# A change to a kernel

A Trainium2 kernel in raw Bass. Each change is traced through the code before it is run; then its result is given, and at the end why.

## The inputs

The reference program's inputs, by name, type and shape:

~~~text
x: float32 [16, 512, 128]
adj: float32 [512, 512]
L0_gnn_alpha_train: float32 [512]
L0_gnn_w: float32 [128, 128]
L0_gnn_d: float32 [128]
L0_gnn_fc_in_w: float32 [128, 128]
L0_gnn_fc_in_b: float32 [128]
L0_ffn_router_w: float32 [8, 128]
L0_ffn_w1: float32 [8, 128, 128]
L0_ffn_b1: float32 [8, 128]
L0_ffn_w2: float32 [8, 128, 128]
L0_ffn_b2: float32 [8, 128]
~~~

## The kernel

This version passes the check below. Parts that the changes do not touch are left out, as marked.

~~~python
import concourse.bass as bass
from concourse import mybir
from contextlib import ExitStack
from math import comb as binomial
FP32 = mybir.dt.float32
F32R = mybir.dt.float32r
I32 = mybir.dt.int32
ALU = mybir.AluOpType
ACT = mybir.ActivationFunctionType
AX = mybir.AxisListType
P = 128
STEPS = 8
DT = 1.0 / STEPS
EPS = 1e-5
BABY = 3
LAG = 4
LOW_DVE = (0, 3, 4, 8, 15)
RING = 5
def build(nc, x, adj, alpha, w, d, fc_w, fc_b, router_w, w1, b1, w2, b2, comb_rows, out):
    B, N, D = x.shape
    E = router_w.shape[0]
    NT = N // P
    GB = 2
    GROUPS = B // GB
    T = NT * GB
    ITEMS = GB * E
    W = GB * D
    C = 2 * E
    V = 5 * E
    K = STEPS + 1
    assert D == P and K == BABY * BABY and N == 512
    ctx = ExitStack()
    with ctx:
        def sb(name, shape, dt=FP32):
            return ctx.enter_context(nc.sbuf_tensor(name, shape, dt))
        def sem(name):
            return ctx.enter_context(nc.semaphore(name))
        ident = sb("ident", [P, P])
        ident_dt = sb("ident_dt", [P, P])
        alpha_rows = sb("alpha_rows", [NT, P])
        rows = sb("rows", [E + 2 + E, P])
        cols = sb("cols", [P, NT + E + 2 + E])
        A_COL, B1_COL, D_COL, FB_COL, RT_COL = 0, NT, NT + E, NT + E + 1, NT + E + 2
        node = sb("node", [P, 6, NT])
        ones = sb("ones", [P, P], F32R)
        dclip = sb("dclip", [P, 1])
        w_raw = sb("w_raw", [P, 2, P])
        wT = sb("wT", [P, 2, P])
        LT = sb("LT", [P, BABY, 2, NT, N], F32R)
        M = sb("M", [P, 2, BABY, BABY, D], F32R)
        bias = sb("bias", [P, NT, BABY, D])
        w1s = sb("w1s", [P, 2, E, D], F32R)
        w2s = sb("w2s", [P, 2, E, D], F32R)
        b2s = sb("b2s", [GB * V, GB, D], F32R)
        rts = sb("rts", [P, C], F32R)
        rank_i = sb("rank_i", [P, T, E], I32)
        rank = sb("rank", [P, T, E])
        nhalf = sb("nhalf", [P, T])
        xn = sb("xn", [P, NT, GB, D])
        xg = sb("xg", [P, NT, GB, D])
        x0 = sb("x0", [P, NT, GB, D])
        x0s = sb("x0s", [P, 2, NT, GB, D], F32R)
        GT = sb("GT", [P, GB, BABY, 2, N], F32R)
        y1s = GT[:, 1].rearrange("p i s n -> p (i s n)")[:, 0:2 * T * D] \
            .rearrange("p (s t b c) -> p s t b c", s=2, t=NT, b=GB)
        Q = sb("Q", [P, BABY, NT, GB, D])
        y1 = Q[:, 2]
        x1 = Q[:, 0]
        w12_raw = Q[:, 0:2].rearrange("p k t b c -> p k (t b) c")
        Rp = Q[:, 2].rearrange("p t b c -> p (t b) c")
        scr = sb("scr", [P, 2, K, D])
        SK = scr[:, 0]
        crep = scr[:, 1]
        z = scr[:, 0, 0:T, :].rearrange("p (t b) c -> p t b c", b=GB)
        res = scr[:, 1, 0:T, :].rearrange("p (t b) c -> p t b c", b=GB)
        bn = sb("bn", [P, 2, T, 6])
        mv = sb("mv", [P, 2, 3, T])
        ve = sb("ve", [P, 2, T])
        rstd = sb("rstd", [P, 2, T])
        zT = sb("zT", [P, 2, GB, N], F32R)
        zT_next = sb("zT_next", [P, 2, N], F32R)
        rt = sb("rt", [P, 6, T, E])
        rm = sb("rm", [P, 10, T])
        cc = sb("cc", [P, T, 5, E])
        combT = sb("combT", [GB * V, N], F32R)
        comb_out = sb("comb_out", [GB * V, N])
        work = sb("work", [P, 5, N])
        hid = work[:, 0:2]
        scaled = work[:, 2:5]
        Lnat = work[:, 0:4]
        scs = sb("scs", [P, RING, 2, N], F32R)
        Lns = scs[:, 0:NT, :, :].rearrange("p r s n -> p s r n")
        y2s = scs[:, 0:NT].rearrange("p r s n -> p (r s n)")[:, 0:2 * T * D] \
            .rearrange("p (s t b c) -> p s t b c", s=2, t=NT, b=GB)
        yT = sb("yT", [P, N])
        outs = sb("outs", [P, GB, NT, D])
        b2_raw = yT[0:GB * V, :].rearrange("p (s b c) -> p s b c", s=2, c=D)
        b2_high = outs[0:GB * V, 0, 0:GB, :]
        v2_diag = outs[:, 1]
        def rep(i):
            if i % E < 6:
                return GT[:, i // E].rearrange("p i s n -> p (i s) n")[:, i % E, :].bitcast(FP32)
            return Q[:, 1 + i // E].rearrange("p t b c -> p (t b c)").rearrange("p (r n) -> p r n", n=N)[:, i % E - 6, :]
        bank = [ctx.enter_context(nc.psum_tensor(f"bank{i}", [P, 512], FP32)) for i in range(8)]
        rows_in, alpha_in, w_in, fc_in, w12_in, b2_in = (
            sem(n) for n in ("rows_in", "alpha_in", "w_in", "fc_in", "w12_in", "b2_in"))
        adj_in = [sem(f"adj_in{t}") for t in range(NT)]
        adj_scaled = sem("adj_scaled")
        pool_const, pool_own = sem("pool_const"), sem("pool_own")
        rows_t, w_t, cols_ready, sig_exp = sem("rows_t"), sem("w_t"), sem("cols_ready"), sem("sig_exp")
        node_ready = sem("node_ready")
        set_own = sem("set_own")
        lnat_ready, lnat_hi, lnat_lo = sem("lnat_ready"), sem("lnat_hi"), sem("lnat_lo")
        wt_ready, weff_mm = sem("wt_ready"), sem("weff_mm")
        pow_mm, pow_ready = sem("pow_mm"), sem("pow_ready")
        lt_mm, lt_hi, lt_lo = sem("lt_mm"), sem("lt_hi"), sem("lt_lo")
        fr_mm, crep_mm, crep_ready = sem("fr_mm"), sem("crep_mm"), sem("crep_ready")
        m_sum, m_hi, m_lo = sem("m_sum"), sem("m_hi"), sem("m_lo")
        ones_ready, v2_mm, v2_read = sem("ones_ready"), sem("v2_mm"), sem("v2_read")
        wsp_hi, wsp_lo = sem("wsp_hi"), sem("wsp_lo")
        small_ready, b2_zero = sem("small_ready"), sem("b2_zero")
        x_in = [sem(f"x_in{b}") for b in range(GB)]
        xg_copied = sem("xg_copied")
        ln_own = [sem("ln1_own"), sem("ln2_own")]
        ln_ve = [sem("ln1_ve"), sem("ln2_ve")]
        ln_rstd = [sem("ln1_rstd"), sem("ln2_rstd")]
        x0_ready = sem("x0_ready")
        x0_hi, x0_lo = sem("x0_hi"), sem("x0_lo")
        x0t_mm, x0t_hi, x0t_lo = sem("x0t_mm"), sem("x0t_hi"), sem("x0t_lo")
        gt_mm, gt_hi, gt_lo = sem("gt_mm"), sem("gt_hi"), sem("gt_lo")
        q_mm, q_ready = sem("q_mm"), sem("q_ready")
        y2_hi, y2_lo = sem("y2_hi"), sem("y2_lo")
        y1_mm, y1_add = sem("y1_mm"), sem("y1_add")
        y1_hi, y1_lo = sem("y1_hi"), sem("y1_lo")
        xq_ready = sem("xq_ready")
        h8_mm, x1_add = sem("h8_mm"), sem("x1_add")
        z_ready, res_ready = sem("z_ready"), sem("res_ready")
        zt_mm, zt_hi, zt_lo = sem("zt_mm"), sem("zt_hi"), sem("zt_lo")
        zt_moved = sem("zt_moved")
        lg_mm, rt_own, rt_pre, rt_exp, comb_ready = (sem(n) for n in ("lg_mm", "rt_own", "rt_pre", "rt_exp", "comb_ready"))
        ct_mm, ct_copied, ct_high = sem("ct_mm"), sem("ct_copied"), sem("ct_high")
        comb_stored = sem("comb_stored")
        rep_in = [sem(f"rep_in{k}") for k in range(5)]
        up_mm, gelu_done, sc_ready = sem("up_mm"), sem("gelu_done"), sem("sc_ready")
        sc_hi, down_mm = sem("sc_hi"), sem("down_mm")
        sc_lo_pool, sc_lo_dve = sem("sc_lo_pool"), sem("sc_lo_dve")
        yt_copied, ot_mm = sem("yt_copied"), sem("ot_mm")
        out_add = sem("out_add")
        out_stored = sem("out_stored")
        LN_OWN = T + 2
        RT_OWN = 23
        GT_BANK = [2, 3, 0, 1]
        Y1_BANK = [2, 3, 0, 1]
        H8_BANK = [4, 5, 6, 7]
        REP_ITEMS = [0, 2, 6, 8, 14]
        Z_ITEM = 11
        UP_BANK, SUM_BANK = [4, 5, 6], [0, 1]
        X0_BANK, X0_SETUP = [0, 5], [6, 7]
        CREP_BANK, FR_BANK, V2_BANK = [1, 2, 3], [2, 0, 7], 2
        ZT_BANK, OT_BANK, LG_BANK, CT_BANK = [7, 3], [2, 6], 7, 7
        x_v = x.rearrange("(g b) (t p) c -> g b p t c", b=GB, p=P)
        out_v = out.rearrange("(g b) (t p) c -> g b p t c", b=GB, p=P)
        def of_group(v, g, b):
            return v[bass.ds(g, 1), b, :, :, :].rearrange("o p t c -> p (o t) c")
        def q_tile(i):
            return (i // 2) % GB, 2 * (i // 4) + i % 2
        def zt_part(s, b):
            return zT_next[:, s, :] if b == GB - 1 else zT[:, s, b, :]
        def wait_low(engine, h, i):
            by_dve = sum(k <= i for k in LOW_DVE)
            if i in LOW_DVE:
                engine.wait_ge(sc_lo_dve, len(LOW_DVE) * h + by_dve)
            else:
                engine.wait_ge(sc_lo_pool, (ITEMS - len(LOW_DVE)) * h + i + 1 - by_dve)
        block = ctx.enter_context(nc.Block())
        @block.sync
        def _(sp):
# ... lines 178 to 180 left out
            def load_x(g):
                for b in range(GB):
                    sp.dma_start(xn[:, :, b, :], of_group(x_v, g, b)).then_inc(x_in[b], 16)
            def next_x(g):
                sp.wait_ge(x0_ready, g)
                sp.wait_ge(xg_copied, g)
                load_x(g)
            def store(h):
                for b in range(GB):
                    sp.wait_ge(out_add, 1 + GB * h + b + 1)
                    sp.dma_start(of_group(out_v, h, b), outs[:, b, :, :]).then_inc(out_stored, 16)
            load_x(0)
            for t in range(NT):
                sp.dma_start(Lnat[:, t, :], adj[t * P:(t + 1) * P, :]).then_inc(adj_in[t], 16)
            sp.dma_start(w_raw[:, 0, :], w).then_inc(w_in, 16)
            for k, src in ((D_COL, d), (FB_COL, fc_b)):
                sp.dma_start(rows[k - NT:k - NT + 1, :], src.rearrange("(o p) -> o p", o=1)).then_inc(rows_in, 16)
            for k, src in ((B1_COL, b1), (RT_COL, router_w)):
                sp.dma_start(rows[k - NT:k - NT + E, :], src).then_inc(rows_in, 16)
            sp.dma_start(w_raw[:, 1, :], fc_w).then_inc(fc_in, 16)
            sp.dma_start(w12_raw[:, 0], w1.rearrange("e c f -> c e f")).then_inc(w12_in, 16)
            sp.dma_start(w12_raw[:, 1], w2.rearrange("e f c -> f e c")).then_inc(w12_in, 16)
# ... lines 203 to 207 left out
            def replicate(h, k, count, b, e):
                first = rep(b * E + e)
                dst = bass.AP(first.tensor, first.offset, [list(first.ap[0]), [N, count], [1, N]])
                src = comb_rows[bass.ds(h, 1), b, e:e + count, :].rearrange("o e n -> (o e) n").partition_broadcast(P)
                sp.dma_start(dst, src).then_inc(rep_in[k], 16)
            def expert_weights(h, g=None):
                sp.wait_ge(ct_copied, h + 1)
                for b in range(GB):
                    sp.dma_start(comb_rows[bass.ds(h, 1), b, :, :].rearrange("o e n -> (o e) n"),
                                 comb_out[b * V + 4 * E:(b + 1) * V, :]).then_inc(comb_stored, 16)
                if g is not None:
                    sp.wait_ge(q_ready, T * g + T)
                else:
                    sp.wait_ge(sc_ready, ITEMS * h)
                sp.wait_ge(comb_stored, 32 * h + 32)
                replicate(h, 0, 2, 0, 0)
                replicate(h, 1, 4, 0, 2)
                if g is not None:
                    sp.wait_ge(y1_add, NT * g + NT)
                replicate(h, 2, 2, 0, 6)
                if g is not None:
                    sp.wait_ge(h8_mm, NT * g + NT)
                replicate(h, 3, 6, 1, 0)
# ... lines 231 to 244 left out
        def _(pool):
            nc.gpsimd.memset(ident[:, :], 0.0).then_inc(pool_own, 1)
            pool.wait_ge(pool_own, 1)
            nc.gpsimd.affine_select(out=ident[:, :], in_=ident[:, :], compare_op=ALU.not_equal, fill=1.0,
                                    base=0, pattern=[[-1, P]], channel_multiplier=1).then_inc(pool_const, 1)
            nc.gpsimd.iota(rank_i[:, :, :], pattern=[[0, T], [-1, E]], base=E, channel_multiplier=0)
# ... lines 251 to 254 left out
            def inverse_root(n, g):
                pool.wait_ge(ln_ve[n], g + 1)
                nc.gpsimd.tensor_tensor(rstd[:, n, :], ve[:, n, :], nhalf[:, :], ALU.pow).then_inc(ln_rstd[n], 1)
            def low_x0(g):
                for b in range(GB):
                    pool.wait_ge(x0_hi, GB * g + b + 1)
                    nc.gpsimd.tensor_tensor(x0s[:, 1, :, b], x0[:, :, b], x0s[:, 0, :, b].bitcast(FP32),
                                            ALU.subtract).then_inc(x0_lo, 1)
            def item_low(h, i):
                pool.wait_ge(sc_hi, ITEMS * h + i + 1)
                nc.gpsimd.tensor_tensor(scs[:, i % RING, 1, :], scaled[:, i % 3, :],
                                        scs[:, i % RING, 0, :].bitcast(FP32), ALU.subtract).then_inc(sc_lo_pool, 1)
            def residual(h):
                pool.wait_ge(z_ready, h + 1)
                pool.wait_ge(out_add, 1 + GB * h)
                nc.gpsimd.tensor_tensor(res, x1, z, ALU.add).then_inc(res_ready, 1)
# ... lines 271 to 277 left out
            def iteration(g, first=False, final=False):
# ... lines 279 to 287 left out
                if first:
                    inverse_root(1, g)
                else:
                    for i in range(ITEMS):
                        if i not in LOW_DVE:
                            item_low(g - 1, i)
# ... lines 294 to 299 left out
            residual(GROUPS - 1)
            for i in range(ITEMS):
                if i not in LOW_DVE:
                    item_low(GROUPS - 1, i)
        @block.scalar
        def _(act):
            def high(dst, src):
                return nc.scalar.activation(dst, src, ACT.Copy)
            act.wait_ge(cols_ready, 1)
            nc.scalar.activation(node[:, 0, :], cols[:, A_COL:A_COL + NT], ACT.Exp, scale=-1.0).then_inc(sig_exp, 1)
            def high_x0(g):
                act.wait_ge(x0_ready, g + 1)
                for b in range(GB):
                    high(x0s[:, 0, :, b], x0[:, :, b]).then_inc(x0_hi, 1)
            def copy_x(g):
                act.wait_ge(x0_ready, g + 1)
                if not (isinstance(g, int) and g == 0):
                    act.wait_ge(xq_ready, g)
                high(xg[:, :, :, :], xn[:, :, :, :]).then_inc(xg_copied, 1)
            def high_x0t(g, banks=X0_BANK):
                for b in range(GB):
                    act.wait_ge(x0t_mm, GB * g + b + 1)
                    high(GT[:, b, 0, 0, :], bank[banks[b]][:, :]).then_inc(x0t_hi, 1)
            def high_gt(g, k, turn):
                act.wait_ge(gt_mm, 2 * GB * g + turn + 1)
                high(GT[:, k // 2, 1 + k % 2, 0, :], bank[GT_BANK[k]][:, :]).then_inc(gt_hi, 1)
            def high_lt(k, tiles=range(NT)):
                for a in tiles:
                    act.wait_ge(lt_mm, NT * k + a + 1)
                    high(LT[:, k, 0, a, :], bank[4 + a][:, :]).then_inc(lt_hi, 1)
# ... lines 330 to 349 left out
            act.wait_ge(m_sum, BABY)
            high(M[:, 0], SK.rearrange("p (j i) c -> p j i c", i=BABY)).then_inc(m_hi, 1)
            high_lt(2)
            def copy_sum(h, b):
                act.wait_ge(down_mm, ITEMS * h + E * (b + 1))
                if b:
                    act.wait_ge(ot_mm, GB * h + b)
                high(yT[:, :], bank[SUM_BANK[b]][:, :]).then_inc(yt_copied, 1)
            def high_z(g, b):
                act.wait_ge(zt_mm, GB * g + b + 1)
                high(zt_part(0, b), bank[ZT_BANK[b]][:, :]).then_inc(zt_hi, 1)
            def route_exp(h):
                act.wait_ge(rt_pre, h + 1)
                nc.scalar.activation(rt[:, 1], rt[:, 0], ACT.Exp).then_inc(rt_exp, 1)
            def move_zt(h):
                act.wait_ge(zt_lo, GB * h + GB)
                high(zT[:, :, GB - 1, :], zT_next[:, :, :]).then_inc(zt_moved, 1)
            def copy_comb(h):
                act.wait_ge(ct_mm, h + 1)
                if not (isinstance(h, int) and h == 0):
                    act.wait_ge(comb_stored, 32 * h)
                high(comb_out[:, :], bank[CT_BANK][0:GB * V, :]).then_inc(ct_copied, 1)
                high(combT[:, :], bank[CT_BANK][0:GB * V, :]).then_inc(ct_high, 1)
            def item_high(h, i):
                act.wait_ge(sc_ready, ITEMS * h + i + 1)
                if i >= RING:
                    act.wait_ge(down_mm, ITEMS * h + i - RING + 1)
                high(scs[:, i % RING, 0, :], scaled[:, i % 3, :]).then_inc(sc_hi, 1)
            def experts(h, g=None, more=False):
                for i in range(ITEMS):
                    act.wait_ge(up_mm, ITEMS * h + i + 1)
                    if i >= 2:
                        act.wait_ge(sc_ready, ITEMS * h + i - 1)
                    e = i % E
                    nc.scalar.activation(hid[:, i % 2, :], bank[UP_BANK[i % 3]][:, :], ACT.Gelu,
                                         bias=cols[:, B1_COL + e:B1_COL + e + 1]).then_inc(gelu_done, 1)
                    if i >= 1:
                        item_high(h, i - 1)
                    if i == Z_ITEM + 1 and g is not None:
                        high_z(g, 0)
                    if i == Z_ITEM + 2:
                        if g is not None:
                            high_z(g, 1)
                        copy_sum(h, 0)
                item_high(h, ITEMS - 1)
                if g is not None:
                    route_exp(g)
                if more:
                    high_x0t(g + 1)
                copy_sum(h, 1)
            def iteration(g, first=False, final=False):
# ... lines 401 to 415 left out
                if first:
# ... lines 417 to 422 left out
                    route_exp(g)
                else:
                    experts(g - 1, g, not final)
                    if not final:
# ... lines 427 to 436 left out
        def _(dve):
            v = nc.vector
            def low(dst, src, hi):
                return v.tensor_tensor(dst, src, hi.bitcast(FP32), ALU.subtract)
            def ln_stats(n, g, src, t):
                v.bn_stats(bn[:, n, t, :], src[:, t // GB, t % GB, :]).then_inc(ln_own[n], 1)
            def ln_var(n, g):
# ... lines 444 to 448 left out
                dve.wait_ge(ln_own[n], LN_OWN * g + T + 1)
                v.tensor_tensor(mv[:, n, 1, :], mv[:, n, 1, :], mv[:, n, 1, :], ALU.mult)
                v.tensor_scalar(mv[:, n, 0, :], mv[:, n, 0, :], 0.5, None, ALU.mult)
                v.tensor_scalar(mv[:, n, 2, :], mv[:, n, 2, :], 1.0 / D, EPS, ALU.mult, ALU.add).then_inc(ln_own[n], 1)
                dve.wait_ge(ln_own[n], LN_OWN * g + T + 2)
                v.scalar_tensor_tensor(out=ve[:, n, :], in0=mv[:, n, 1, :], scalar=0.25, in1=mv[:, n, 2, :],
                                       op0=ALU.mult, op1=ALU.add).then_inc(ln_ve[n], 1)
            def ln_scale(n, dst, src, t):
                return v.tensor_scalar(dst[:, t // GB, t % GB, :], src[:, t // GB, t % GB, :],
                                       mv[:, n, 0, t:t + 1], rstd[:, n, t:t + 1], ALU.subtract, ALU.mult)
            def norm_x_stats(g, b):
                dve.wait_ge(x_in[b], 16 * g + 16)
                for t in range(NT):
                    ln_stats(0, g, xn, t * GB + b)
            def norm_x_scale(g, part, parts):
                if part == 0:
                    dve.wait_ge(ln_rstd[0], g + 1)
                for t in range(T * part // parts, T * (part + 1) // parts):
                    last = ln_scale(0, x0, xn, t)
                if part == parts - 1:
                    last.then_inc(x0_ready, 1)
            own = [0]
            def step(ins):
                own[0] += 1
                ins.then_inc(set_own, 1)
                dve.wait_ge(set_own, own[0])
            def low_lt(k, tiles=range(NT)):
                for a in tiles:
                    dve.wait_ge(lt_hi, NT * k + a + 1)
                    low(LT[:, k, 1, a, :], bank[4 + a][:, :], LT[:, k, 0, a, :]).then_inc(lt_lo, 1)
            def low_x0t(g, b, banks=X0_BANK):
                dve.wait_ge(x0t_hi, GB * g + b + 1)
                low(GT[:, b, 0, 1, :], bank[banks[b]][:, :], GT[:, b, 0, 0, :]).then_inc(x0t_lo, 1)
            def low_gt(g, k, turn):
                dve.wait_ge(gt_hi, 2 * GB * g + turn + 1)
                low(GT[:, k // 2, 1 + k % 2, 1, :], bank[GT_BANK[k]][:, :],
                    GT[:, k // 2, 1 + k % 2, 0, :]).then_inc(gt_lo, 1)
            def power_out(n, first, count, src):
                dve.wait_ge(pow_mm, n)
                v.tensor_copy(Rp[:, first - 1:first - 1 + count, :],
                              src[:, 0:count * P].rearrange("p (k c) -> p k c", c=P)).then_inc(pow_ready, 1)
            dve.wait_ge(rows_t, 1)
            v.tensor_copy(cols[:, 0:NT], bank[0][:, 0:NT]).then_inc(cols_ready, 1)
            dve.wait_ge(sig_exp, 1)
            step(v.tensor_scalar(node[:, 1, :], node[:, 0, :], 1.0, None, ALU.add))
            step(v.reciprocal(node[:, 2, :], node[:, 1, :]))
            v.tensor_scalar(node[:, 3, :], node[:, 2, :], DT * 0.5, None, ALU.mult).then_inc(node_ready, 1)
            step(v.tensor_scalar(node[:, 0, :], node[:, 2, :], -DT * 0.5, 1.0 - DT, ALU.mult, ALU.add))
            for b in range(GB):
                norm_x_stats(0, b)
            ln_var(0, 0)
            dve.wait_ge(pool_const, 1)
            def diagonal(t):
                dve.wait_ge(adj_scaled, t + 1)
                diag = Lnat[:, t, t * P:(t + 1) * P]
                v.scalar_tensor_tensor(out=diag, in0=ident[:, :], scalar=node[:, 0, t:t + 1],
                                       in1=diag, op0=ALU.mult, op1=ALU.add).then_inc(lnat_ready, 1)
            for t in range(NT):
                diagonal(t)
            norm_x_scale(0, 0, 1)
            low_lt(0, [0])
            for b in range(GB):
                dve.wait_ge(x0_hi, b + 1)
                low(x0s[:, 1, :, b], x0[:, :, b], x0s[:, 0, :, b]).then_inc(x0_lo, 1)
                low_lt(0, [b + 1])
            low_lt(0, range(GB + 1, NT))
            dve.wait_ge(rows_t, 2)
            dve.wait_ge(w_t, 1)
            v.tensor_copy(cols[:, NT:], bank[1][:, 2 * P:2 * P + E + 2 + E]).then_inc(cols_ready, 1)
            dve.wait_ge(cols_ready, 2)
            step(v.tensor_scalar(dclip[:, :], cols[:, D_COL:D_COL + 1], 0.0, 1.0, ALU.max, ALU.min))
            v.tensor_copy(wT[:, 0, :], bank[1][:, 0:P])
            v.tensor_scalar(wT[:, 1, :], bank[1][:, 0:P], dclip[:, :], None, ALU.mult).then_inc(wt_ready, 1)
            v.tensor_scalar(ident_dt[:, :], ident[:, :], DT, None, ALU.mult)
            v.tensor_scalar(ones[:, :], ident[:, :], 0.0, 1.0, ALU.mult, ALU.add).then_inc(ones_ready, 1)
            dve.wait_ge(weff_mm, 1)
            v.tensor_scalar(Rp[:, 0, :], bank[1][:, P:2 * P], DT, None, ALU.mult).then_inc(pow_ready, 1)
            low_gt(0, 0, 0)
            low_gt(0, 2, 1)
            power_out(1, 2, 1, bank[3])
            for b in range(GB):
                low_x0t(0, b, X0_SETUP)
            step(v.tensor_reduce(node[:, 4, :], Lnat, AX.X, ALU.add))
            power_out(2, 3, 2, bank[3])
            low_lt(1, [0])
            power_out(3, 5, 4, bank[1])
            def sum_powers(i):
                for k in range(STEPS - i):
                    last = v.scalar_tensor_tensor(out=SK[:, k, :], in0=Rp[:, i - 1, :], scalar=DT * binomial(k + i, i),
                                                  in1=ident_dt[:, :] if i == 1 else SK[:, k, :],
                                                  op0=ALU.mult, op1=ALU.add)
                step(last)
            dve.wait_ge(pow_ready, 4)
            sum_powers(1)
            low_lt(1, [1])
            sum_powers(2)
            low_lt(1, [2])
            for c in range(BABY):
                dve.wait_ge(crep_mm, c + 1)
                for r in range(BABY):
                    k = STEPS - (BABY * c + r)
                    last = v.tensor_scalar(crep[:, k, :], bank[CREP_BANK[c]][:, r * D:(r + 1) * D],
                                           float(binomial(STEPS, k)), None, ALU.mult)
                last.then_inc(crep_ready, 1)
            sum_powers(3)
            low_lt(1, [3])
            for i in range(4, STEPS):
                sum_powers(i)
            step(v.tensor_copy(rts[:, 0:E], cols[:, RT_COL:RT_COL + E]))
            low(rts[:, E:C], cols[:, RT_COL:RT_COL + E], rts[:, 0:E])
            dve.wait_ge(b2_in, 16 * 4 * GB)
            step(v.tensor_copy(b2_high.bitcast(F32R), b2_raw[:, 1]))
            step(v.tensor_tensor(b2_high, b2_raw[:, 1], b2_high, ALU.subtract))
            step(v.tensor_copy(b2s[:, :, :], b2_raw[:, 0]))
            v.tensor_tensor(b2s[:, :, :], b2s[:, :, :].bitcast(FP32), b2_high, ALU.add).then_inc(small_ready, 1)
            for c in range(BABY):
                dve.wait_ge(fr_mm, c + 1)
                for r in range(BABY):
                    k = STEPS - (BABY * c + r)
                    src = bank[FR_BANK[c]][:, r * D:(r + 1) * D]
                    if k == STEPS:
                        last = v.tensor_copy(SK[:, k, :], src)
                    else:
                        last = v.scalar_tensor_tensor(out=SK[:, k, :], in0=src, scalar=float(binomial(STEPS, k)),
                                                      in1=ident_dt[:, :] if k == STEPS - 1 else SK[:, k, :],
                                                      op0=ALU.mult, op1=ALU.add)
                last.then_inc(m_sum, 1)
                if c > 0:
                    low_gt(0, 2 * c - 1, 1 + c)
            dve.wait_ge(m_hi, 1)
            low(M[:, 1], SK.rearrange("p (j i) c -> p j i c", i=BABY), M[:, 0]).then_inc(m_lo, 1)
            low_lt(2, [0])
            def bias_term(i):
                cj = crep.rearrange("p (j i) c -> p j i c", i=BABY)
                for t in range(NT):
                    last = v.scalar_tensor_tensor(out=bias[:, t], in0=cj[:, :, i, :], scalar=node[:, 3 + i, t:t + 1],
                                                  in1=cj[:, :, 0, :] if i == 1 else bias[:, t],
                                                  op0=ALU.mult, op1=ALU.add)
                step(last)
            dve.wait_ge(crep_ready, BABY)
            bias_term(1)
            dve.wait_ge(v2_mm, 1)
            v.tensor_tensor(v2_diag, bank[V2_BANK][:, :].rearrange("p (t c) -> p t c", c=P),
                            ident[:, :].unsqueeze(1).to_broadcast([P, NT, P]), ALU.mult).then_inc(v2_read, 1)
            dve.wait_ge(v2_read, 1)
            step(v.tensor_reduce(node[:, 5, :], v2_diag, AX.X, ALU.add))
            bias_term(2)
            low_lt(2, range(1, NT))
            def route(h):
                def per_token(k):
                    return rm[:, k, :].unsqueeze(2).to_broadcast([P, T, E])
                def twice(a):
                    return a.unsqueeze(2).to_broadcast([P, T, 2, E])
                def largest(prob, k):
                    return [
                        lambda: v.tensor_reduce(rm[:, k, :], prob, AX.X, ALU.max),
                        lambda: v.tensor_tensor(rt[:, 5], prob, per_token(k), ALU.is_equal),
                        lambda: v.tensor_tensor(rt[:, 5], rt[:, 5], rank[:, :, :], ALU.mult),
                        lambda: v.tensor_reduce(rm[:, 9, :], rt[:, 5], AX.X, ALU.max),
                    ]
                lg = bank[LG_BANK][:, 0:T * C].rearrange("p (t s e) -> p t e s", s=2, e=E)
                before_exp = [
                    lambda: v.tensor_reduce(rt[:, 2], lg, AX.X, ALU.add),
                    lambda: v.tensor_reduce(rm[:, 0, :], rt[:, 2], AX.X, ALU.max),
                ]
                after_exp = [
                    lambda: v.tensor_reduce(rm[:, 1, :], rt[:, 1], AX.X, ALU.add),
                    lambda: v.reciprocal(rm[:, 2, :], rm[:, 1, :]),
                    lambda: v.tensor_tensor(rt[:, 0], rt[:, 1], per_token(2), ALU.mult),
                    *largest(rt[:, 0], 3),
                    lambda: v.tensor_tensor(rt[:, 3], rt[:, 5], per_token(9), ALU.is_equal),
                    lambda: v.scalar_tensor_tensor(out=rt[:, 2], in0=rt[:, 3], scalar=-2.0, in1=rt[:, 0],
                                                   op0=ALU.mult, op1=ALU.add),
                    *largest(rt[:, 2], 4),
                    lambda: v.tensor_tensor(rt[:, 4], rt[:, 5], per_token(9), ALU.is_equal),
                    lambda: v.tensor_tensor(rt[:, 3], rt[:, 3], rt[:, 4], ALU.add),
                    lambda: v.tensor_tensor(rm[:, 5, :], rm[:, 3, :], rm[:, 4, :], ALU.add),
                    lambda: v.tensor_scalar(rm[:, 6, :], rm[:, 5, :], 1e-12, None, ALU.max),
                    lambda: v.reciprocal(rm[:, 7, :], rm[:, 6, :]),
                    lambda: v.tensor_tensor(rt[:, 5], rt[:, 3], rt[:, 0], ALU.mult),
                    lambda: v.tensor_tensor(rt[:, 4], rt[:, 5], per_token(7), ALU.mult),
                    lambda: v.tensor_copy(cc[:, :, 0:4:2, :].bitcast(F32R), twice(rt[:, 4])),
                ]
                assert len(before_exp) + len(after_exp) == RT_OWN, len(before_exp) + len(after_exp)
                def step(n):
                    (before_exp + after_exp)[n]().then_inc(rt_own, 1)
                    dve.wait_ge(rt_own, RT_OWN * h + n + 1)
                def start():
                    dve.wait_ge(lg_mm, h + 1)
                    for n in range(len(before_exp)):
                        step(n)
                    v.tensor_tensor(rt[:, 0], rt[:, 2], per_token(0), ALU.subtract).then_inc(rt_pre, 1)
                def go_on(part, parts=4):
                    if part == 0:
                        dve.wait_ge(rt_exp, h + 1)
                    n, m = len(before_exp), len(after_exp)
                    for k in range(n + m * part // parts, n + m * (part + 1) // parts):
                        step(k)
                    if part == parts - 1:
                        v.tensor_copy(cc[:, :, 4, :], rt[:, 4])
                        v.tensor_tensor(cc[:, :, 1:4:2, :], twice(rt[:, 4]), cc[:, :, 0:4:2, :],
                                        ALU.subtract).then_inc(comb_ready, 1)
                return start, go_on
            def low_z(g, b):
                dve.wait_ge(zt_hi, GB * g + b + 1)
                low(zt_part(1, b), bank[ZT_BANK[b]][:, :], zt_part(0, b)).then_inc(zt_lo, 1)
            def add_out(h, b):
                dve.wait_ge(ot_mm, GB * h + b + 1)
                dve.wait_ge(res_ready, h + 1)
                dve.wait_ge(out_stored, 1 + 32 * h)
                v.tensor_tensor(outs[:, b, :, :], bank[OT_BANK[b]][:, :].rearrange("p (t c) -> p t c", c=D),
                                res[:, :, b, :], ALU.add).then_inc(out_add, 1)
            def scale_item(h, i):
                dve.wait_ge(gelu_done, ITEMS * h + i + 1)
                if i in REP_ITEMS:
                    dve.wait_ge(rep_in[REP_ITEMS.index(i)], 16 * h + 16)
                if i >= 3:
                    wait_low(dve, h, i - 3)
                v.tensor_tensor(scaled[:, i % 3, :], hid[:, i % 2, :], rep(i),
                                ALU.mult).then_inc(sc_ready, 1)
            def item_low(h, i):
                dve.wait_ge(sc_hi, ITEMS * h + i + 1)
                low(scs[:, i % RING, 1, :], scaled[:, i % 3, :], scs[:, i % RING, 0, :]).then_inc(sc_lo_dve, 1)
            def norm_x1(g, part):
                if part in (1, 2):
# ... lines 674 to 679 left out
                elif 6 <= part < 9:
# ... lines 681 to 684 left out
                    if part == 8:
                        last.then_inc(z_ready, 1)
            def experts(h, g=None, more=False):
                for i in range(ITEMS):
                    scale_item(h, i)
                    if i - 1 in LOW_DVE:
                        item_low(h, i - 1)
                    if g is not None:
                        norm_x1(g, i)
                    if i in (Z_ITEM + 1, Z_ITEM + 2) and g is not None:
                        low_z(g, i - Z_ITEM - 1)
                if ITEMS - 1 in LOW_DVE:
                    item_low(h, ITEMS - 1)
                add_out(h, 0)
                if g is not None:
                    route_start, route_on = route(g)
                    route_start()
                if more:
# ... lines 703 to 705 left out
                    low_gt(g + 1, 0, 0)
                elif g is not None:
                    for part in range(4):
                        route_on(part)
# ... lines 710 to 714 left out
            def iteration(g, first=False, final=False):
# ... lines 716 to 721 left out
                def low_y2(p):
                    dve.wait_ge(y2_hi, 2 * g + p + 1)
                    low(y2s[:, 1, 2 * p:2 * p + 2], Q[:, 2, 2 * p:2 * p + 2],
                        y2s[:, 0, 2 * p:2 * p + 2]).then_inc(y2_lo, 1)
                if first:
                    dve.wait_ge(wsp_lo, 2)
                else:
                    dve.wait_ge(res_ready, g)
                for i in range(T):
# ... lines 731 to 743 left out
                def low_y1(t):
                    dve.wait_ge(y1_hi, NT * g + t + 1)
                    low(y1s[:, 1, t], y1[:, t], y1s[:, 0, t]).then_inc(y1_lo, 1)
# ... lines 747 to 764 left out
                if first:
# ... lines 766 to 778 left out
                    route_on(1)
                else:
                    experts(g - 1, g, not final)
            iteration(0, first=True)
# ... lines 783 to 787 left out
        def _(pe):
            def mm3(dst, wh, wl, xh, xl, start, stop):
                pe.matmul(dst, wh, xh, start=start, stop=False)
                pe.matmul(dst, wh, xl, start=False, stop=False)
                return pe.matmul(dst, wl, xh, start=False, stop=stop)
            def nodes_product_tile(k, t):
                b, pw = k // 2, k % 2
                last = mm3(bank[GT_BANK[k]][:, :], x0s[:, 0, t, b, :], x0s[:, 1, t, b, :],
                           LT[:, pw, 0, t, :], LT[:, pw, 1, t, :], t == 0, t == NT - 1)
                if t == NT - 1:
                    last.then_inc(gt_mm, 1)
            def nodes_product(k):
                for t in range(NT):
                    nodes_product_tile(k, t)
            def transpose_x0(b, banks=X0_BANK):
                for t in range(NT):
                    last = pe.transpose(bank[banks[b]][:, t * P:(t + 1) * P], x0[:, t, b, :], ident[:, :])
                last.then_inc(x0t_mm, 1)
            def times_powers(dst, left, c):
                first = BABY * c
                if first == 0:
                    pe.matmul(dst[:, 0:D], left, ident[:, :], start=True, stop=True)
                    first = 1
                return pe.matmul(dst[:, (first - BABY * c) * D:BABY * D], left, Rp[:, first - 1:BABY * (c + 1) - 1, :],
                                 start=True, stop=True)
            def power_tile(k, a):
                for t in range(NT):
                    c = slice(a * P, (a + 1) * P)
                    last = mm3(bank[4 + a][:, :], Lns[:, 0, t, c], Lns[:, 1, t, c],
                               LT[:, k - 1, 0, t, :], LT[:, k - 1, 1, t, :], t == 0, t == NT - 1)
                last.then_inc(lt_mm, 1)
            pe.wait_ge(pool_const, 1)
            pe.wait_ge(alpha_in, 16)
            pe.transpose(bank[0][:, 0:NT], alpha_rows[:, :], ident[0:NT, 0:NT]).then_inc(rows_t, 1)
            for t in range(NT):
                pe.wait_ge(lnat_ready, t + 1)
                for a in range(NT):
                    last = pe.transpose(bank[4 + a][:, t * P:(t + 1) * P], Lnat[:, t, a * P:(a + 1) * P], ident[:, :])
                    if t == NT - 1:
                        last.then_inc(lt_mm, 1)
# ... lines 828 to 832 left out
            R = E + 2 + E
            pe.transpose(bank[1][:, 2 * P:2 * P + R], rows[:, :], ident[0:R, 0:R]).then_inc(rows_t, 1)
            pe.wait_ge(w_in, 16)
            pe.transpose(bank[1][:, 0:P], w_raw[:, 0, :], ident[:, :]).then_inc(w_t, 1)
            pe.wait_ge(x0_lo, GB)
            nodes_product(2)
            pe.wait_ge(wt_ready, 1)
            pe.matmul(bank[1][:, P:2 * P], wT[:, 1, :], wT[:, 0, :], start=True, stop=True).then_inc(weff_mm, 1)
            for b in range(GB):
                transpose_x0(b, X0_SETUP)
# ... lines 843 to 858 left out
            def feature_powers(c):
                times_powers(bank[FR_BANK[c]], w_raw[:, 1, :], c).then_inc(fr_mm, 1)
            pe.wait_ge(fc_in, 16)
            pe.wait_ge(crep_ready, 2)
# ... lines 863 to 882 left out
            def horner(src, banks, done, ready, parts):
                for tiles, count in parts:
                    pe.wait_ge(ready, count)
                    for t in range(NT):
                        yield tiles, t
                        for m in tiles:
                            c = slice(t * P, (t + 1) * P)
                            last = mm3(bank[banks[t]][:, 0:W], LT[:, 2, 0, m, c], LT[:, 2, 1, m, c],
                                       src[:, 0, m], src[:, 1, m], m == 0, m == NT - 1)
                        if tiles[-1] == NT - 1:
                            last.then_inc(done, 1)
            def logits(h):
                pe.wait_ge(zt_lo, GB * h + GB)
                for t in range(T):
                    for s in range(2):
                        c = slice((t // GB) * P, (t // GB + 1) * P)
                        last = pe.matmul(bank[LG_BANK][:, t * C:(t + 1) * C], zt_part(s, t % GB)[:, c], rts[:, :],
                                         start=(s == 0), stop=(s == 1))
                last.then_inc(lg_mm, 1)
            def transpose_comb(h):
                pe.wait_ge(comb_ready, h + 1)
                for t in range(NT):
                    last = pe.transpose(bank[CT_BANK][0:GB * V, t * P:(t + 1) * P],
                                        cc[:, t * GB:(t + 1) * GB, :, :].rearrange("p b k e -> p (b k e)"), ident[:, :])
                last.then_inc(ct_mm, 1)
            def transpose_z(g, b):
                pe.wait_ge(z_ready, g + 1)
                for t in range(NT):
                    last = pe.transpose(bank[ZT_BANK[b]][:, t * P:(t + 1) * P], z[:, t, b, :], ident[:, :])
                last.then_inc(zt_mm, 1)
            def transpose_out(h, b):
                pe.wait_ge(yt_copied, GB * h + b + 1)
                for t in range(NT):
                    last = pe.transpose(bank[OT_BANK[b]][:, t * P:(t + 1) * P], yT[:, t * P:(t + 1) * P], ident[:, :])
                last.then_inc(ot_mm, 1)
            def experts(h, g=None, more=False):
                for s in range(ITEMS + LAG):
                    if s < ITEMS:
                        b, e = s // E, s % E
                        if s >= 3:
                            pe.wait_ge(gelu_done, ITEMS * h + s - 2)
                        elif g is not None:
                            pe.wait_ge(x1_add, NT * g + s + 1)
                        elif UP_BANK[s] in OT_BANK:
                            pe.wait_ge(out_add, 1 + GB * h)
                        if s == E:
                            pe.wait_ge(zt_moved, h + 1)
                        mm3(bank[UP_BANK[s % 3]][:, :], w1s[:, 0, e, :], w1s[:, 1, e, :],
                            zT[:, 0, b, :], zT[:, 1, b, :], True, True).then_inc(up_mm, 1)
                        if e == LAG - 1:
                            pe.matmul(bank[SUM_BANK[b]][:, :], b2s[:, b, :], combT[:, :], start=True, stop=False)
                    if s == Z_ITEM and g is not None:
                        transpose_z(g, 0)
                    if s == Z_ITEM + 1 and g is not None:
                        transpose_z(g, 1)
                    if s == ITEMS - 1 and g is not None:
                        logits(g)
                    if s == ITEMS and more:
                        pe.wait_ge(x0_ready, g + 2)
                        transpose_x0(0)
                    if s == ITEMS + 1 and more:
                        pe.wait_ge(gelu_done, ITEMS * h + ITEMS - 2)
                        transpose_x0(1)
                    i = s - LAG
                    if i >= 0:
                        b, e = i // E, i % E
                        wait_low(pe, h, i)
                        mm3(bank[SUM_BANK[b]][:, :], w2s[:, 0, e, :], w2s[:, 1, e, :],
                            scs[:, i % RING, 0, :], scs[:, i % RING, 1, :], False, e == E - 1).then_inc(down_mm, 1)
                    if s == E + LAG + 3:
                        transpose_out(h, 0)
                if more:
                    pe.wait_ge(x0_lo, GB * (g + 1) + GB)
                    pe.wait_ge(out_add, 1 + GB * h + 1)
                    nodes_product(0)
                transpose_out(h, 1)
                if more:
                    nodes_product(1)
                    pe.wait_ge(x0t_lo, GB * g + 2 * GB)
                    nodes_product(2)
            def iteration(g, first=False, final=False):
                if not first:
                    nodes_product(3)
                else:
                    pe.wait_ge(m_lo, 1)
                    pe.wait_ge(v2_read, 1)
                for i in range(T):
                    b, t = q_tile(i)
                    if i in (0, 2):
                        pe.wait_ge(gt_lo, 2 * GB * g + (2 * GB if first else 2 * b + 2))
                    if i >= 4:
                        pe.wait_ge(q_ready, T * g + i - 3)
                    dst = bank[GT_BANK[i % 4]][:, 0:BABY * D]
                    c = slice(t * P, (t + 1) * P)
                    for k in range(BABY):
                        last = mm3(dst, GT[:, b, k, 0, c], GT[:, b, k, 1, c], M[:, 0, :, k, :], M[:, 1, :, k, :],
                                   k == 0, k == BABY - 1)
                    last.then_inc(q_mm, 1)
                    if i == NT - 1 and not first:
                        transpose_comb(g - 1)
                if first:
                    pe.wait_ge(lt_lo, BABY * NT)
                    pe.wait_ge(small_ready, 1)
                for tiles, t in horner(y2s, Y1_BANK, y1_mm, y2_lo, [((0, 1), 2 * g + 1), ((2, 3), 2 * g + 2)]):
                    if tiles[0] == 0:
                        pe.wait_ge(q_ready, T * g + NT + t + 1)
                if not first:
                    pe.wait_ge(ct_high, g)
                for _ in horner(y1s, H8_BANK, h8_mm, y1_lo,
                                [((0,), NT * g + 1), ((1,), NT * g + 2), ((2, 3), NT * g + 4)]):
                    pass
                if first:
                    pe.wait_ge(x0_ready, g + 2)
                    transpose_x0(0)
                    pe.wait_ge(x1_add, NT * g + 2)
                    transpose_x0(1)
                    pe.wait_ge(x0_lo, GB * (g + 2))
                    nodes_product(0)
                    nodes_product(1)
                    transpose_z(g, 0)
                    pe.wait_ge(x0t_lo, GB * (g + 2))
                    nodes_product(2)
                    pe.wait_ge(gt_lo, 2 * GB * (g + 1) + 2)
                    transpose_z(g, 1)
                    logits(g)
                else:
                    experts(g - 1, g, not final)
            iteration(0, first=True)
            with pe.Fori(1, GROUPS - 1) as g:
                iteration(g)
            iteration(GROUPS - 1, final=True)
            transpose_comb(GROUPS - 1)
            pe.wait_ge(ct_high, GROUPS)
            experts(GROUPS - 1)
_INS = ['x', 'adj', 'L0_gnn_alpha_train', 'L0_gnn_w', 'L0_gnn_d', 'L0_gnn_fc_in_w', 'L0_gnn_fc_in_b',
        'L0_ffn_router_w', 'L0_ffn_w1', 'L0_ffn_b1', 'L0_ffn_w2', 'L0_ffn_b2']
def kernel(**inputs):
# ... lines 1020 to 1025 left out
    for name in _INS:
        a = _np.ascontiguousarray(inputs[name])
        arrays[f"in_{name}_dram"] = a
        args.append(nc.dram_tensor(f"in_{name}_dram", a.shape, _mybir.dt.from_np(a.dtype), kind="ExternalInput").ap())
    shape = arrays["in_x_dram"].shape
    E, (B, N) = inputs["L0_ffn_router_w"].shape[0], shape[0:2]
    args.append(nc.dram_tensor("comb_rows", (B // 2, 2, E, N), _mybir.dt.float32, kind="Internal").ap())
    args.append(nc.dram_tensor("out_0_dram", shape, _mybir.dt.float32, kind="ExternalOutput").ap())
# ... lines 1034 to 1037 left out
~~~

## The check

Each version is built for the chip and then run in the instruction-level simulator with its race detector on. The run must end, and the outputs must be finite and agree with the reference within bounds. A version can fail by a data race, a semaphore race, a deadlock, NaN or inf, wrong values, a read of memory that it has not written, or a refusal by the build. The simulator fills memory that was never written with NaN and refuses most reads of bytes that still belong to an earlier tile.

## Change 1, to the kernel above

~~~diff
--- before.py
+++ after.py
@@ -13,9 +13,9 @@
 DT = 1.0 / STEPS
 EPS = 1e-5
 BABY = 3
-LAG = 4
+LAG = 5
 LOW_DVE = (0, 3, 4, 8, 15)
-RING = 5
+RING = 6
 def build(nc, x, adj, alpha, w, d, fc_w, fc_b, router_w, w1, b1, w2, b2, comb_rows, out):
     B, N, D = x.shape
     E = router_w.shape[0]
@@ -36,7 +36,6 @@
         def sem(name):
             return ctx.enter_context(nc.semaphore(name))
         ident = sb("ident", [P, P])
-        ident_dt = sb("ident_dt", [P, P])
         alpha_rows = sb("alpha_rows", [NT, P])
         rows = sb("rows", [E + 2 + E, P])
         cols = sb("cols", [P, NT + E + 2 + E])
@@ -44,8 +43,6 @@
         node = sb("node", [P, 6, NT])
         ones = sb("ones", [P, P], F32R)
         dclip = sb("dclip", [P, 1])
-        w_raw = sb("w_raw", [P, 2, P])
-        wT = sb("wT", [P, 2, P])
         LT = sb("LT", [P, BABY, 2, NT, N], F32R)
         M = sb("M", [P, 2, BABY, BABY, D], F32R)
         bias = sb("bias", [P, NT, BABY, D])
@@ -88,6 +85,8 @@
         hid = work[:, 0:2]
         scaled = work[:, 2:5]
         Lnat = work[:, 0:4]
+        w_raw = work[:, 4, 0:2 * P].rearrange("p (k c) -> p k c", c=P)
+        wT = work[:, 4, 2 * P:4 * P].rearrange("p (k c) -> p k c", c=P)
         scs = sb("scs", [P, RING, 2, N], F32R)
         Lns = scs[:, 0:NT, :, :].rearrange("p r s n -> p s r n")
         y2s = scs[:, 0:NT].rearrange("p r s n -> p (r s n)")[:, 0:2 * T * D] \
@@ -96,6 +95,7 @@
         outs = sb("outs", [P, GB, NT, D])
         b2_raw = yT[0:GB * V, :].rearrange("p (s b c) -> p s b c", s=2, c=D)
         b2_high = outs[0:GB * V, 0, 0:GB, :]
+        ident_dt = outs[:, 0, GB, :]
         v2_diag = outs[:, 1]
         def rep(i):
             if i % E < 6:
@@ -519,7 +519,7 @@
             step(v.tensor_scalar(dclip[:, :], cols[:, D_COL:D_COL + 1], 0.0, 1.0, ALU.max, ALU.min))
             v.tensor_copy(wT[:, 0, :], bank[1][:, 0:P])
             v.tensor_scalar(wT[:, 1, :], bank[1][:, 0:P], dclip[:, :], None, ALU.mult).then_inc(wt_ready, 1)
-            v.tensor_scalar(ident_dt[:, :], ident[:, :], DT, None, ALU.mult)
+            v.tensor_scalar(ident_dt, ident[:, :], DT, None, ALU.mult)
             v.tensor_scalar(ones[:, :], ident[:, :], 0.0, 1.0, ALU.mult, ALU.add).then_inc(ones_ready, 1)
             dve.wait_ge(weff_mm, 1)
             v.tensor_scalar(Rp[:, 0, :], bank[1][:, P:2 * P], DT, None, ALU.mult).then_inc(pow_ready, 1)
@@ -535,7 +535,7 @@
             def sum_powers(i):
                 for k in range(STEPS - i):
                     last = v.scalar_tensor_tensor(out=SK[:, k, :], in0=Rp[:, i - 1, :], scalar=DT * binomial(k + i, i),
-                                                  in1=ident_dt[:, :] if i == 1 else SK[:, k, :],
+                                                  in1=ident_dt if i == 1 else SK[:, k, :],
                                                   op0=ALU.mult, op1=ALU.add)
                 step(last)
             dve.wait_ge(pow_ready, 4)
@@ -570,7 +570,7 @@
                         last = v.tensor_copy(SK[:, k, :], src)
                     else:
                         last = v.scalar_tensor_tensor(out=SK[:, k, :], in0=src, scalar=float(binomial(STEPS, k)),
-                                                      in1=ident_dt[:, :] if k == STEPS - 1 else SK[:, k, :],
+                                                      in1=ident_dt if k == STEPS - 1 else SK[:, k, :],
                                                       op0=ALU.mult, op1=ALU.add)
                 last.then_inc(m_sum, 1)
                 if c > 0:
~~~

### Trace

1. The diff, hunk by hunk.
 - `LAG` goes 4→5 and `RING` 5→6. This touches the `scs` shape and slots `i % RING`, the `down_mm` wait in `item_high`, the PE down-product step `s - LAG`, the bias matmul at `e == LAG - 1`, and `transpose_out(h, 0)` at `s == E + LAG + 3`.
 - The `ident_dt` buffer is removed.
 - The `w_raw` and `wT` buffers are removed.
 - `w_raw` and `wT` become views of `work[:, 4]`.
 - `ident_dt` becomes `outs[:, 0, GB, :]`.
 - Three uses drop `[:, :]`.

2. Space. `LOW_DVE` holds 15, and the split `i % E < 6` with `REP_ITEMS` fits E=8, ITEMS=16, T=8, NT=4. Bytes per partition:
 - `ident`, `alpha_rows`, `rows`, `cols`, `node`, `ones`, `dclip`: 2236.
 - `LT` 49152, `M` 9216, `bias` 6144, `w1s`+`w2s` 16384, `b2s` 1024, `rts` 64: 84220 so far.
 - `rank_i`, `rank`, `nhalf` 544, `xn`+`xg`+`x0` 12288, `x0s` 8192, `GT` 24576, `Q` 12288, `scr` 9216: 151324.
 - `bn`, `mv`, `ve`, `rstd` 704, `zT` 8192, `zT_next` 4096, `rt` 1536, `rm` 320, `cc` 1280, `combT`+`comb_out` 4096: 171548.
 - `work` 10240, `scs` 24576, `yT` 2048, `outs` 4096: 212508.

 The Trainium skill's SBUF page gives about 208 KiB usable, about 212,800. Rounding `cols` and `dclip` up to 32 bytes adds 36, for 212544. It fits with about 300 bytes left.

3. Does `work[:, 4]` clash with `Lnat`? `Lnat = work[:, 0:4]`, so no. It is the same memory as `scaled[:, 2]`, first written by `scale_item(0, 2)` in iteration 1. The last printed reader of `w_raw` is `feature_powers`, which ends in `fr_mm`, and DVE does `dve.wait_ge(fr_mm, c + 1)` up to 3 in setup. `wT` is read by the `weff_mm` matmul, which DVE waits for. Setup readers among the omitted PE lines are followed by DVE waits on `pow_mm`, `crep_mm` and `v2_mm`, though their operands are not shown. The writers are the two DMAs (`w_in`, `fc_in`) and the DVE copy, under the same views. The 256+256 elements fill the row of 512 exactly.

4. `ident_dt` is `outs[:, 0, 2, :]`. `b2_high` takes `outs[0:80, 0, 0:2, :]` and `v2_diag` takes `outs[:, 1]`; all three are disjoint. DVE writes it before `ones_ready`, and `sum_powers(1)` reads it after several `step` waits. Its last reader is the `k == STEPS - 1` term, on DVE. The first later write is `add_out(0, 0)`, also DVE, far behind `step` waits. In the write and in `sum_powers(1)` the operands are fp32 SBUF on DVE in the same quadrant, and in the `k == STEPS - 1` term `src` is the one PSUM input, hence legal.

5. Ring reuse. `item_high(h, 6)` writes slot 0 and waits for `down_mm` 16h+1, so item 0 has been consumed. Item 11 writes slot 5 and waits for 16h+6, item 5. Item 15 writes slot 3 and waits for 16h+10, item 9. Across h, slots 0..5 are protected by `copy_sum(h, 1)`, where ACT waited for `down_mm` 16h+16. `item_low` follows `sc_hi`. `Lns` and `y2s` stay in slots 0..3. Ring reuse holds.

6. Could the larger lag block? `item_high(j)` needs the down product of j-6, done by PE at step j-1. ACT has by then run gelu j+1, which needs PE's up product of step j+1, later than that. PE's down product at step s needs the low part of item s-5, which depends on up products no later than s-3. There is no cycle in the ring.

7. Bias matmul. It now falls at e=4: s=4 for b=0 and s=12 for b=1. The first down products are item 0 at s=5 and item 8 at s=13. `start=True` therefore still comes first in each of banks 0 and 1, and item 7's product at s=12 goes to bank 0. Correct order.

8. `transpose_out(h, 0)` moves from s=8+4+3=15 to s=16. What stands at s=16? In program order: `if s == ITEMS and more:` with `pe.wait_ge(x0_ready, g + 2)` and `transpose_x0(0)`, then the down product of item 11, then `transpose_out(h, 0)` with `pe.wait_ge(yt_copied, GB * h + b + 1)`. So `transpose_x0(0)` now precedes the `yt_copied` wait, where it used to follow it.

9. Does that matter for a bank? `X0_BANK = [0, 5]` puts `transpose_x0(0)` in bank 0. `SUM_BANK = [0, 1]` makes bank 0 the expert sum for b=0, read by ACT in `copy_sum(h, 0)`: `high(yT[:, :], bank[SUM_BANK[b]][:, :]).then_inc(yt_copied, 1)`. Only `yt_copied` reports that read directly. The question is whether another wait on PE before s=16 implies it.

10. ACT order at i=13: gelu 13, `item_high(12)`, `high_z(g, 1)`, `copy_sum(h, 0)`; then gelu 14. PE waits up to s=16:
 - s=15 up product: `gelu_done` 16h+13, meaning gelu 12, before the copy.
 - s=15 `logits(g)`: `zt_lo` 2g+2, from `low_z(g, 1)`, which waits for `zt_hi` 2g+2, from `high_z(g, 1)`. That is the ACT instruction just before the copy.
 - s=15 down product of item 10: `wait_low(10)`, behind `sc_hi` of item 10, earlier still.
 - The next, `gelu_done` 16h+14 at s=17, is both too late and too low: it covers gelu 13.

 None of these covers `copy_sum(h, 0)`.

11. Could `x0_ready` g+2 cover it? Its DVE position for a non-first iteration is in omitted lines (`iteration`, `experts` and `norm_x1` are partly left out). Were it behind DVE's `add_out(h, 0)`, which waits for `ot_mm`, PE would wait at s=16 for something behind its own later `transpose_out(h, 0)`, a hang. The visible shape argues against that: ACT's printed `experts` has no `high_x0`, the first-iteration PE branch waits for `x0_ready` without any experts running, and only three lines stand hidden between `if more:` and `low_gt(g + 1, 0, 0)`. A normalisation done in the iteration body, before the experts, says nothing about the copy.

12. Consequence. For each g of the `Fori(1, GROUPS - 1)` loop, where `more` is true, PE's write to bank 0 and ACT's read of bank 0 are unordered. The skill's PSUM page says two engines on one bank and quadrant at once collide, and asks for a semaphore by bank. If the copy comes late, the sum is lost as well. With `more` false (the final iteration and the last `experts`) the bank is not rewritten there.

13. Other moves: `transpose_out(h, 0)` writes bank 2, and `nodes_product(0)` into bank 2 still waits for `out_add` 2h+2. `transpose_x0(1)` in bank 5 waits for gelu 13, bank 5's last user. Both hold.

14. Weighing. Space, overlays, ring and bias order hold. The fault is the bank 0 transpose that slipped ahead of the `yt_copied` wait, unordered whatever the timing turns out to be. A hang through `x0_ready` is a lesser possibility resting on omitted lines. The forecast is a data race on PSUM bank 0.

Verdict before the run: it fails with a data race (chance of passing: 6 in 100).

### Result

The version failed with a data race.

~~~text
PsumBankConflict: PSUM bank conflict (core 0): PE WRITE(bank0) and the earlier Activation READ(bank0) both use PSUM bank 0, partitions 0-31, and nothing orders them: the earlier instruction is Activation instruction #90 and engine PE is only synchronized with Activation instructions through #89.
Prior Instruction I-659 : ACT Activation wait:S[down_mm]>=R[Activation_tmp_592] out=[dt.float32@yT_set:[[512, 128], [1, 512]]] in=[dt.float32@bank0_set:[[512, 128], [1, 512]], 0, 1, 0] func=ActivationFunctionType.Copy  update:S[yt_copied]++1
Current Instruction I-2938 :  PE Matmult wait:S[x0_ready]>=R[PE_tmp_2935] out=[dt.float32@bank0_set:[[512, 128], [1, 128]]] in=[dt.float32@ident_set:[[128, 128], [1, 128]], dt.float32@x0_set:[[1024, 128], [1, 128]]] start_tensor_calc=True stop_tensor_calc=True is_transpose=True tile_size=(128, 128) tile_position=(0, 0) 
~~~

## Trying a fix

Steps 8 to 12 found it: ACT's `yt_copied` instruction #90 is `copy_sum(h, 0)` reading bank 0, PE's Matmult on `x0_ready` is `transpose_x0(0)` writing it, and PE is synchronized only through #89. `LAG = 5` made `E + LAG + 3` equal 16. The `yt_copied` wait must return to step 15, ahead of the write.

~~~diff
--- before.py
+++ after.py
@@ -950,5 +950,5 @@
                         mm3(bank[SUM_BANK[b]][:, :], w2s[:, 0, e, :], w2s[:, 1, e, :],
                             scs[:, i % RING, 0, :], scs[:, i % RING, 1, :], False, e == E - 1).then_inc(down_mm, 1)
-                    if s == E + LAG + 3:
+                    if s == E + LAG + 2:
                         transpose_out(h, 0)
                 if more:
~~~

`E + LAG + 2` is 15, so PE waits for `yt_copied` before `transpose_x0(0)` at step 16. No hang follows: item 7's product is at step 12, and ACT reaches `copy_sum(h, 0)` at i=13 needing PE only through its up product at step 13 and both `transpose_z` calls. Bank 2 is written at the same step as before the change. Space is unaltered. The remaining risk is an overlay reader in left-out lines or a later fault not yet reached. Chance of passing: 92 in 100.

The patched version passed the check.

The pass confirms that a `yt_copied` wait at step 15 puts `copy_sum(h, 0)` before `transpose_x0(0)` without a hang. It cures the fault and keeps the lag, the ring and the overlays. The transpose returns to its step of the first kernel. Step 15 is not the only place that would do: a `yt_copied` wait at step 16, ahead of `transpose_x0(0)`, would order the pair as well. The list of what ACT needs from PE before `copy_sum(h, 0)` left out the `down_mm` waits of `item_high`; the last of them, in `item_high(h, 12)`, needs item 6's product, which PE issues at step 11, so there is still no hang. `E + LAG + 2` would slip again at `LAG = 6`, and the version was not run on a chip.

## Why change 1 failed

The deciding rule is on the Trainium skill's PSUM page and in the message: two engines on one bank and quadrant need an order. In the first kernel `E + LAG + 3` was 8+4+3 = 15, so `transpose_out(h, 0)` took its `yt_copied` wait one step ahead of the `s == ITEMS` block. No other wait covered the read. On a chip, overlap raises `PSUM_COLLISION` and can spoil the read, and a late copy would read transposed x0.

The trace in hindsight. Steps 8 to 10 decided it, and the run bears them out.

One detail of step 4 is false: between the DVE write of `ident_dt` and `sum_powers(1)` the code has one `step` wait, on the `tensor_reduce` into `node[:, 4, :]`, and then the wait on `pow_ready`, not several `step` waits. The order it argues for still holds. Step 3 leaves out one writer: beside the DVE copy into `wT[:, 0, :]`, the DVE `tensor_scalar` writes `wT[:, 1, :]`. It too comes before the `weff_mm` matmul, through `wt_ready`. The recount gives 212508 bytes, 212544 with rounding, and about 300 left. The ring waits 16h+1, 16h+6 and 16h+10, and the bias steps 4 and 12, also agree.

Step 11 rested on left-out lines. The message settles its doubt in this respect: the wait on `x0_ready` does not cover the copy, and the run reached this PE instruction without hanging. Step 3 rested partly on omitted PE lines. The pass of the patched version, which keeps the overlays, shows no simulator fault there.

To carry over. When a pipeline lag constant changes, recompute every step index derived from it against those fixed by another constant. Check that each wait that freed a PSUM bank still precedes the bank's next writer in the same queue.
